# A change to a kernel

A Trainium2 kernel in raw Bass. Each change is traced through the code before it is run; then its result is given, and at the end why.

## The inputs

The reference program's inputs, by name, type and shape:

~~~text
L0_attn_a_hidden_states: float32 [2, 512, 512]
L0_attn_a_q_codes: int32 [512, 4096]
L0_attn_a_q_scales: float32 [4, 4096]
L0_attn_a_k_codes: int32 [512, 1024]
L0_attn_a_k_scales: float32 [4, 1024]
L0_attn_a_v_codes: int32 [512, 1024]
L0_attn_a_v_scales: float32 [4, 1024]
L0_attn_a_o_codes: int32 [4096, 512]
L0_attn_a_o_scales: float32 [32, 512]
L0_attn_b_Wq: float32 [512, 512]
L0_attn_b_Wk: float32 [512, 128]
L0_attn_b_Wv: float32 [512, 128]
L0_attn_b_Wo: float32 [512, 512]
L0_ffn_gate_w: float32 [8, 512]
L0_ffn_lora_A: float32 [8, 64, 512]
L0_ffn_lora_B: float32 [8, 512, 64]
~~~

## The kernel

This version passes the check below. Parts that the changes do not touch are left out, as marked.

~~~python
from contextlib import ExitStack
import numpy as np
import concourse.bass as bass
from concourse import mybir
F32 = mybir.dt.float32
F16 = mybir.dt.float16
BF16 = mybir.dt.bfloat16
I32 = mybir.dt.int32
U32 = mybir.dt.uint32
ALU = mybir.AluOpType
ACT = mybir.ActivationFunctionType
AX = mybir.AxisListType.X
P = 128
B, S, D = 2, 512, 512
TOK = B * S
NT = TOK // P
ST = S // P
KT = D // P
EPS = 1e-5
A_HEADS, KV_HEADS, A_HD = 32, 8, 128
GROUP = A_HEADS // KV_HEADS
B_HEADS, B_HD = 32, 16
B_ST = 4 * B_HD
B_VD = B_HD + 1
EXPERTS, RANK, TOP_K = 8, 64, 2
X_UP = 2.0 ** 10
# ... lines 27 to 32 stand in the diff
TRI = 10 * P
P_BLOCKS = 20
# ... lines 35 to 53 left out
RING = [("q", 2), ("cc", 6), ("oo", 3),
# ... lines 55 to 62 left out
TAIL_BANK = {3: 6, 4: 5, 5: 1, 6: 6, 7: 4}
T_OFF = {0: 0, 1: S, 3: S + 3 * P, 2: 2 * S}
LN_BANK = {0: (0, 1, 0, 1, 6, 1, 6, 6), 2: (2, 3, 2, 3, 2, 3, 2, 3)}
XN_BANK = {1: (3, 2), 3: (4, 3)}
HALF = NT // 2
GATE_BANK = [(7, 4), (5, 7)]
MT_BANK = [2, 0]
# ... lines 70 to 88 stand in the diff
W_COLS = {"lora_a": KT * EXPERTS * RANK, "lora_b": KT * D, "b_q": KT * D, "b_kv": KT * 2 * KV_HEADS * B_HD,
          "b_o": KT * D, "gate": KT * EXPERTS}
QUANT = ("q", "k", "v", "o")
QUANT_COLS = {"q": P, "k": P // 4, "v": P // 4, "o": P}
def set_place(q):
    return q % KV_HEADS, q // KV_HEADS
def step_bank(at):
# ... lines 96 to 102 left out
def ring_holder(kind, k, place):
    i = ring_place(kind, k) - 4
    while i >= -28:
        held, back = RING[i % 28], i < 0
        before = held[0] in ("cc", "oo")
# ... lines 108 to 121 left out
def build(nc, t_in, out):
    ctx = ExitStack()
    with ctx:
        def sb(name, shape, dt):
            return ctx.enter_context(nc.sbuf_tensor(name, shape, dt))
        def sem(name):
            return ctx.enter_context(nc.semaphore(name))
        banks = ctx.enter_context(nc.psum_tensor("bank", [P, 8, 512], F32))
        bank = [banks[:, i] for i in range(8)]
        x = sb("x", [P, NT, D], F32)
        xt = sb("xt", [P, 2, KT, TOK], F16)
        xt_hi, xt_lo = xt[:, 0], xt[:, 1]
# ... lines 134 to 140 stand in the diff
        cos_b = sb("cos_b", [P, ST, B_HD // 2], F32)
        sin_b = sb("sin_b", [P, ST, 2, B_HD // 2], F32)
        iota_e = sb("iota_e", [P, EXPERTS], F32)
        minus_half = sb("minus_half", [P, 1], F32)
        one = sb("one", [P, 1], F32)
# ... lines 146 to 178 left out
        smax = sb("smax", [P, 2, ST], F32)
        shift = sb("shift", [P, 2, ST], F32)
# ... lines 181 to 189 stand in the diff
        def sa(name, shape, dt):
            return a_ctx.enter_context(nc.sbuf_tensor(name, shape, dt))
# ... lines 192 to 227 left out
        qt_b = sb("qt_b", [P, B_HEADS // 2, TOK], F16)
        kt_b = sb("kt_b", [P, KV_HEADS, TOK], F16)
# ... lines 230 to 254 left out
        q_stack = staged("q_stack", [P, 2, B_HEADS * B_ST], F16)
        k_stack = staged("k_stack", [P, 2, KV_HEADS * 2 * B_ST], F16)
        stage.close()
# ... lines 258 to 263 stand in the diff
            return (s % 2, 0) if i == 3 else A_BANK[i]
        def a_rows(i, s):
# ... lines 266 to 271 left out
        d_const, d_ident, d_scale, d_out = (sem(n) for n in ("d_const", "d_ident", "d_scale", "d_out"))
        d_x = [sem(f"d_x{t}") for t in range(ST)] + [sem("d_x_rest")]
        d_raw, amaxw_done, redw, invw_done = ([sem(f"{n}{i}") for i in range(2)] for n in (
            "d_raw", "amaxw_done", "redw", "invw_done"))
        w_scaled, whi_done, wlo_done = (sem(n) for n in ("w_scaled", "whi_done", "wlo_done"))
        consts, chain, amaxq_done, redq, invq_done, eight_done, act_ready, top_done = (
            sem(n) for n in ("consts", "chain", "amaxq_done", "redq", "invq_done", "eight_done", "act_ready", "top_done"))
        ln_stat, ln_rstd, xn_ready, xt_ps, xthi_done, xt_done = (sem(n) for n in (
# ... lines 280 to 286 stand in the diff
        q_w, kv_w, o_w = sem("q_w"), sem("kv_w"), sem("o_w")
        proj_ps, proj_read, rot_ready, rothi_done, rot_done, vhi_done = (sem(n) for n in (
            "proj_ps", "proj_read", "rot_ready", "rothi_done", "rot_done", "vhi_done"))
        s_ps, smax_done, shift_done, exp_done, rsum_down, rden_done, phi_done, plo_done = (sem(n) for n in (
            "s_ps", "smax_done", "shift_done", "exp_done", "rsum_down", "rden_done", "phi_done", "plo_done"))
        d_turned, d_rows = ([sem(f"{n}{i}") for i in range(2)] for n in ("d_turned", "d_rows"))
        ctx_ps, ctxhi_done, ctx_done, o_ps, o_added = (sem(n) for n in (
            "ctx_ps", "ctxhi_done", "ctx_done", "o_ps", "o_added"))
        g_ps, dif_done, ex_done, gate_step, h_ps, h_done, hs_done, mt_ps, mthi_done, mt_done, y_ps, y_added = (
            sem(n) for n in ("g_ps", "dif_done", "ex_done", "gate_step", "h_ps", "h_done", "hs_done",
                             "mt_ps", "mthi_done", "mt_done", "y_ps", "y_added"))
# ... lines 298 to 304 stand in the diff
                             "bctxt", "bctx_ps", "bctx"))
# ... lines 306 to 327 left out
        def _(sp):
# ... lines 329 to 340 left out
            for dst, src in ((cos_b, "cos_b"), (sin_b, "sin_b")):
                sp.dma_start(dst[:], t_in[src]).then_inc(d_table, 16)
            sp.dma_start(sel_f[:], t_in["sel"]).then_inc(d_sel, 16)
            def turn_head(j, s, first):
                sp.wait_ge(plo_done, 32 * j + 4 * s + 4)
                if not (first and s < 2):
                    sp.wait_ge(ctx_ps, 8 * j + s - 1)
# ... lines 348 to 352 left out
            def turn_rows(c, t):
                sp.wait_ge(xt_done, NT * c + t + 1)
                sp.dma_start_transpose(xt[:, :, :, t * P:(t + 1) * P].rearrange("p i k n -> p (i k) n"),
                                       rows[:, t % 2].rearrange("p i n -> p (i n)")).then_inc(d_rows[t % 2], 16)
            for t in range(NT):
                turn_rows(1, t)
            def turn_stacks(t):
                ts = slice(t * P, (t + 1) * P)
                sp.wait_ge(bq_lo, t + 1)
# ... lines 362 to 369 stand in the diff
            for t in range(NT):
                sp.wait_ge(y_added, NT + B * ST + t + 1)
                sp.dma_start(o_out[:, t, :], x[:, t, :]).then_inc(d_out, 16)
            sp.wait_ge(d_out, 16 * NT)
        @block.gpsimd
        def _(pool):
            pool.memset(minus_half[:], -0.5).then_inc(consts, 1)
            pool.memset(one[:], 1.0).then_inc(consts, 1)
# ... lines 378 to 380 left out
            pool.memset(mask_w[:, 0:S - P], 0.0).then_inc(consts, 1)
# ... lines 382 to 534 left out
            def weighted(ph):
                for t in range(NT):
                    if t % HALF == 0:
                        pool.wait_ge(wfull_done, 2 * ph + t // HALF + 1)
# ... lines 539 to 541 left out
                    pool.tensor_tensor(hs[:, t % 2].rearrange("p (e r) -> p e r", e=EXPERTS),
                                       hidden[:, t].rearrange("p (e r) -> p e r", e=EXPERTS),
                                       wfull[:, t].unsqueeze(2).broadcast_to([P, EXPERTS, RANK]),
                                       ALU.mult).then_inc(hs_done, 1)
# ... lines 546 to 552 stand in the diff
                        ).then_inc(zeros_done, 1)
            pool.memset(bv[:, :, KV_HEADS * B_VD:], 0.0).then_inc(zeros_done, 1)
            weighted(0)
            for t in range(ST):
                ln_rsqrt(2, t)
# ... lines 558 to 568 stand in the diff
                pool.wait_ge(bq_mul, t + 1)
# ... lines 570 to 574 left out
            def queries_low(t):
                i2 = t % 2
# ... lines 577 to 603 stand in the diff
                block = pt[:, home:home + GROUP, T_OFF[kt]:T_OFF[kt] + P]
                pool.affine_select(block, block, [[0, GROUP], [1, P]], ALU.is_ge, 0.0, base=0, channel_multiplier=-1).then_inc(bkept, 1)
            for t in range(NT):
                queries_rot(t)
                if t:
# ... lines 609 to 622 stand in the diff
                ln_rsqrt(3, t)
            weighted(1)
        @block.scalar
        def _(act):
            def ln_hi(c, t):
                act.wait_ge(xt_ps, NT * (c // 2) + t + 1)
                act.activation(xt_hi[:, :, t * P:(t + 1) * P],
                               bank[LN_BANK[c][t]][:].rearrange("p (k n) -> p k n", k=KT),
                               ACT.Copy, scale=X_UP).then_inc(xthi_done, 1)
            def row_hi(c, t):
# ... lines 633 to 635 left out
                act.activation(rows[:, t % 2, 0], bank[XN_BANK[c][t % 2]][:], ACT.Copy, scale=X_UP).then_inc(xthi_done, 1)
# ... lines 637 to 712 left out
            def b_exps(q, which):
                home = GROUP * ((q + 1) % 2)
                if q == 1:
                    for i in range(2):
                        act.wait_ge(d_q[i], 16 * HALF)
                        act.wait_ge(d_k[i], 16 * HALF)
                for i in which:
                    act.wait_ge(bk_ps, LOADS * q + i + 1)
                    ps = key_bank(LOADS * q + i)
                    if i < 8:
                        f, part, c = i % 2, i // 2 % 2, i // 4
                        act.activation(pt[:, home + 2 * c + f, part * S:(part + 1) * S], ps, ACT.Exp,
                                       scale=c_score_b[:, 0:1]).then_inc(bexp, 1)
                    else:
                        f = i - 8
                        act.activation(pt[:, home + f:home + f + 3:2, 2 * S:TRI], ps.rearrange("p (c n) -> p c n", c=2),
                                       ACT.Exp, scale=c_score_b[:, 0:1]).then_inc(bexp, 1)
# ... lines 730 to 888 left out
            def stack_high(t):
                i2 = t % 2
                act.wait_ge(bk_mul, t + 1)
                act.activation(heads_v(bv, t), bank[6 + t % 2][:, P:2 * P].rearrange("p (h d) -> p h d", d=B_HD),
                               ACT.Copy, scale=PROJ_DN_B).then_inc(bv_done, 1)
# ... lines 894 to 896 left out
                st = q_stack[:, i2].rearrange("p (h a e d) -> p h a e d", h=B_HEADS, a=2, e=2)
                rq = rq1[:, i2].rearrange("p (h d) -> p h d", d=B_HD).unsqueeze(2)
                act.activation(st[:, :, 0], rq.broadcast_to([P, B_HEADS, 2, B_HD]), ACT.Copy).then_inc(bq_hi, 1)
                act.wait_ge(bk_rot, t + 1)
                if t >= 2:
                    act.wait_ge(d_k[t % 2], 16 * (t // 2))
# ... lines 903 to 926 stand in the diff
            m_high(NT + ST + 1, 1.0)
# ... lines 928 to 934 left out
        def _(pe):
# ... lines 936 to 939 left out
            def ln_t(c, t):
# ... lines 941 to 943 left out
                for k in range(KT):
                    mm = pe.transpose(bank[LN_BANK[c][t]][:, k * P:(k + 1) * P],
                                      xn[:, t % 2, k * P:(k + 1) * P], ident[:])
                mm.then_inc(xt_ps, 1)
            def keep_busy(k, n):
                for _ in range(n):
                    pe.matmul(bank[k][:, 0:S - P], mask_w[:, 0:P], mask_w[:, 0:S - P], start=True, stop=True)
# ... lines 951 to 962 left out
            def ring_wait(j, kind, k, place):
# ... lines 964 to 966 left out
                name, i, back = held
# ... lines 968 to 975 left out
            def project(j, kind, s, place):
# ... lines 977 to 990 left out
                if kind == "v":
                    for t in range(ST):
                        c0 = (b * ST + t) * P
                        for g in range(KT):
                            mm = three(o_ap[:, t * P:(t + 1) * P], xt_hi[:, g, c0:c0 + P], xt_lo[:, g, c0:c0 + P],
                                       wkv_hi[:, 1, g], wkv_lo[:, 1, g], g, KT)
                else:
                    for g in range(KT):
# ... lines 999 to 1001 left out
                        mm = three(o_ap[:], a_hi, a_lo, xt_hi[:, g, cols], xt_lo[:, g, cols], g, KT)
                mm.then_inc(proj_ps, 1)
            def scores(j, s, first, zeros_to=None):
# ... lines 1005 to 1011 left out
                for i in A_ORDER:
# ... lines 1013 to 1026 left out
                    mm = pe.matmul(o_ap, q_lo[:, s, qs], k_hi[:, b, 0:w], start=False, stop=True)
                    if i != 0:
                        mm.then_inc(s_ps, 1)
            def a_pv(j, kind, s, ring_j, place):
# ... lines 1031 to 1036 left out
                for kt in range(ST):
# ... lines 1038 to 1045 left out
                    mm = pe.matmul(o_ap, v_lo[:, b, vs], hi, start=False, stop=(kt == ST - 1))
                mm.then_inc(ctx_ps, 1)
            def a_out(j, half, kind, t, ring_j, place):
# ... lines 1049 to 1054 left out
                for hh in range(GROUP):
                    mm = three(bank[ring_bank(kind, t)][:], ctx_hi[:, b * GROUP + hh, ts],
                               ctx_lo[:, b * GROUP + hh, ts], wo_hi[:, half, hh], wo_lo[:, half, hh], hh, GROUP)
                mm.then_inc(o_ps, 1)
            def tail_out(t, heads):
# ... lines 1060 to 1066 left out
                for hh in heads:
                    mm = three(bank[TAIL_BANK[t]][:], ctx_hi[:, b * GROUP + hh, ts], ctx_lo[:, b * GROUP + hh, ts],
# ... lines 1069 to 1181 left out
            def turn(m, src, ready, count):
# ... lines 1183 to 1186 left out
                for k in range(KT):
                    mm = pe.transpose(bk[:, k * P:(k + 1) * P], src[:, k * P:(k + 1) * P], ident[:])
                mm.then_inc(mt_ps, 1)
            def second(m, name):
                wh = w_hi[name][:].rearrange("p (k n) -> p k n", k=KT)
                wl = w_lo[name][:].rearrange("p (k n) -> p k n", k=KT)
                pe.wait_ge(mt_done, m + 1)
                if m >= 2:
                    pe.wait_ge(y_added, m - 1)
                for k in range(KT):
                    ks = slice(k * P, (k + 1) * P)
                    mm = three(bank[y_bank(m)][:], mt_hi[:, m % 2, ks], mt_lo[:, m % 2, ks], wh[:, k], wl[:, k], k, KT)
                mm.then_inc(y_ps, 1)
            def wide(out_ap, t, name, n, ks=range(KT)):
# ... lines 1201 to 1203 left out
                for k in ks:
                    mm = three(out_ap, xt_hi[:, k, ts], xt_lo[:, k, ts], wh[:, k], wl[:, k], k, KT)
# ... lines 1206 to 1248 left out
            def b_mask(out_at):
                for n in range(2):
                    w = B_MASK_W + n * P
                    m = B_MASK + n * P // 2
                    for f in range(2):
                        rows = slice(f * P // 2, (f + 1) * P // 2)
                        mm = pe.matmul(out_at[f][:, n * P // 2:(n + 1) * P // 2], sel[rows, w:w + P],
                                       sel[rows, m:m + P // 2], start=False, stop=(n == 1))
                return mm
# ... lines 1258 to 1303 stand in the diff
                    c = step // 2
# ... lines 1305 to 1315 stand in the diff
                if first:
                    pe.wait_ge(xt_done, 2 * NT + t + 1)
                    if t >= 2:
                        pe.wait_ge(bq_mul, t - 1)
                mm = wide(bank[t % 2][:], t, "b_q", D, range(0 if first else KT // 2, KT if last else KT // 2))
                if last:
                    mm.then_inc(bq_ps, 1)
# ... lines 1323 to 1331 left out
                project_kv(t)
# ... lines 1333 to 1363 stand in the diff
                    if quad:
                        pe.wait_ge(bctx, quad)
                pe.wait_ge(bkept, ST * quad + kt + 1)
                w = S - kt * P
                for hh in range(GROUP):
                    rows = slice(hh * P // GROUP, (hh + 1) * P // GROUP)
                    mm = pe.matmul(bank[CTX_BANK][rows, kt * P:S], bv[:, b * ST + kt, j * B_VD:j * B_VD + P // GROUP],
                                   pt[:, GROUP * ((quad + 1) % 2) + hh, T_OFF[kt]:T_OFF[kt] + w], start=(kt == 0),
                                   stop=(kt == ST - 1))
                if kt == ST - 1:
                    mm.then_inc(bctxt_ps, 1)
            def b_ctx_turn(quad):
                pe.wait_ge(bctxt, quad + 1)
                for t in range(ST):
                    mm = pe.transpose(bank[CTX_BANK][:, t * P:(t + 1) * P], ctx_t[:, t * P:(t + 1) * P], ident[:])
# ... lines 1379 to 1436 stand in the diff
            turn(NT + ST, ctx_b[:, ST], bctx, SETS)
            for t in range(ST, NT):
                if t + 1 < NT:
                    turn(NT + t + 1, ctx_b[:, t + 1], bctx, SETS)
                second(NT + t, "b_o")
            experts(1)
        @block.vector
        def _(dve):
# ... lines 1445 to 1596 left out
            def w_factors(lot):
                c = slice(3 * lot, 3 * lot + 3)
# ... lines 1599 to 1601 left out
                if lot == 0:
                    dve.tensor_tensor(c_ffn[:], p["lora_a"], p["lora_b"], ALU.mult).then_inc(chain, 1)
                    dve.tensor_scalar(c_gate[:], p["gate"], 1.0 / (X_UP * W_UP), None, ALU.mult).then_inc(chain, 1)
# ... lines 1605 to 1611 stand in the diff
                dve.tensor_scalar(c_out_b[:], c_out_b[:], 1.0 / (32.0 * W_UP), None, ALU.mult).then_inc(chain, 1)
                dve.tensor_scalar(c_score_b[:, 1:2], c_score_b[:, 0:1], -k_b, None, ALU.mult).then_inc(chain, 1)
                dve.wait_ge(chain, 12)
                dve.tensor_scalar(c_score_b[:, 0:1], c_score_b[:, 0:1], k_b, None, ALU.mult).then_inc(chain, 1)
# ... lines 1616 to 1744 left out
            def step(ins):
# ... lines 1746 to 1748 left out
            pair = [P, HALF, TOP_K]
            all_e = [P, HALF, TOP_K, EXPERTS]
            def gate_choice(ph, h):
                ts = slice(h * HALF, (h + 1) * HALF)
                tiles = range(h * HALF, (h + 1) * HALF)
# ... lines 1754 to 1767 left out
            def gate_weights(ph, h):
# ... lines 1769 to 1775 left out
                dve.tensor_tensor(wfull[:, ts], chosen[:, ts, 0], chosen[:, ts, 1], ALU.add).then_inc(wfull_done, 1)
            def m_low(m, scale):
                dve.wait_ge(mthi_done, m + 1)
                dve.scalar_tensor_tensor(out=mt_lo[:, m % 2],
                                         in0=bank[MT_BANK[m % 2]][:], scalar=scale, in1=mt_hi[:, m % 2],
                                         op0=ALU.mult, op1=ALU.subtract).then_inc(mt_done, 1)
            def y_add(m, t, factor):
# ... lines 1783 to 1790 stand in the diff
                ln_stats(after, t)
            def experts(ph):
# ... lines 1793 to 1801 left out
                for t in range(NT):
                    if 0 < t < NT - 1:
                        m_low(m0 + t + 1, PROJ_DN_B)
# ... lines 1805 to 1807 left out
                    if t == NT - 1:
                        ln_norm(2, 1)
                        ln_lo(2, 0)
# ... lines 1811 to 1818 stand in the diff
            H2 = B_HD // 2
            def rope_products(src, o1, o2, t):
                heads = src.shape[1] // B_HD
                cs = cos_b[:, t % ST].unsqueeze(1)
# ... lines 1823 to 1830 left out
            def b_ctx(quad):
# ... lines 1832 to 1834 left out
                dve.reciprocal(rden_b[:], ps[:, :, :, B_HD]).then_inc(brden, 1)
                dve.wait_ge(brden, quad + 1)
                dve.tensor_tensor(ctx_b[:, b * ST:(b + 1) * ST, j * GROUP * B_HD:(j + 1) * GROUP * B_HD].rearrange(
                                      "p t (h d) -> p t h d", d=B_HD),
                                  ps[:, :, :, 0:B_HD], rden_b[:].unsqueeze(3).broadcast_to([P, ST, GROUP, B_HD]),
                                  ALU.mult).then_inc(bctx, 1)
            def b_max(q, c, i):
# ... lines 1842 to 1863 stand in the diff
                if t >= 2:
                    dve.wait_ge(bk_lo, t - 1)
                rope_products(bank[6 + t % 2][:, 0:P], rk1[:, t % 2], rk2[:, t % 2], t).then_inc(bk_mul, 1)
            dve.wait_ge(d_table, 32)
# ... lines 1868 to 1873 left out
            rope_q(NT - 2)
# ... lines 1875 to 1891 stand in the diff
                m_low(m, 1.0)
            def out_add(t):
                y_add(NT + t, t, c_out_b)
# ... lines 1895 to 1923 stand in the diff
                    row_lo(3, 0)
                    out_add(2)
            out_add(3)
# ... lines 1927 to 1945 left out
def constants():
# ... lines 1947 to 1953 left out
    idx = np.arange(0, B_HD, 2, dtype=np.float32) / np.float32(B_HD)
    freq = np.float32(1.0 / (2.0 * np.pi)) * (np.float32(theta) ** (-idx)).astype(np.float32)
    scaled = np.where(freq < lo / ctx_len, freq / np.float32(factor), freq)
    smooth = np.clip((ctx_len * freq - np.float32(lo)) / np.float32(hi - lo), 0.0, 1.0).astype(np.float32)
    mid = (1 - smooth) * (freq / np.float32(factor)) + smooth * freq
# ... lines 1959 to 1970 stand in the diff
    ahead = mask[:64, :64].astype(np.float64)
# ... lines 1972 to 1978 stand in the diff
    import concourse.bacc as bacc
    from concourse.bass_utils import run_bass_kernel_spmd
    a = {n: np.asarray(v) for n, v in inputs.items()}
    pre = "L0_attn_a_"
    tiles = lambda w: w.reshape(KT, P, -1).transpose(1, 0, 2).reshape(P, -1)
    def even_odd(w, heads):
# ... lines 1985 to 2015 left out
~~~

## The check

Each version is built for the chip and then run in the instruction-level simulator with its race detector on. The run must end, and the outputs must be finite and agree with the reference within bounds. A version can fail by a data race, a semaphore race, a deadlock, NaN or inf, wrong values, a read of memory that it has not written, or a refusal by the build. The simulator fills memory that was never written with NaN and refuses most reads of bytes that still belong to an earlier tile. The race detector takes semaphore waits and drains, with what follows from them, as order. Queue order serves between TensorE's matmuls and transposes, except in the row-tile case below; on another engine it does not order a compute instruction's write after an earlier compute instruction's read, whatever the distance. It also counts as data races, when nothing orders them, two engines on one PSUM bank and 32-partition quadrant, reads included; two matmuls from different row tiles of one tiling mode into one bank and quadrant; and two Pool instructions in which different Q7 cores both read or both write the same 16 partitions, the cores being counted from each operand's start partition. A wait on an engine's compute instruction covers its earlier compute instructions. Most reads of SBUF or PSUM bytes last written under another tensor's name are refused, padding included.

## Change 1, to the kernel above

~~~diff
--- before.py
+++ after.py
@@ -27,6 +27,7 @@
 W_UP = 2.0 ** 10
 PROJ_DN = 2.0 ** -18
 PROJ_DN_B = 2.0 ** -15
+ROPE_DN_B = 2.0 ** -17
 P_UP = 2.0 ** 15
 MASKED = -1e30
 LOWEST = -3e38
@@ -70,19 +71,17 @@
 PEAK_BANK = 5
 CTX_BANK = 5
 SETS = 2 * KV_HEADS
-B_STEPS = [(0, 0, 3), (0, 0, 2), (0, 0, 1), (0, 1, 3), (0, 1, 2), (0, 1, 1), (1, 0, 2), (1, 0, 3), (0, "max", 0),
-           (1, 0, 1), (1, 1, 3)]
-for _q in range(1, SETS):
-    B_STEPS += [(_q, 1, 2)]
-    B_STEPS += [(_q + 1, 0, 2), (_q + 1, 0, 3)] if _q + 1 < SETS else []
-    B_STEPS += [(_q, 1, 1)]
-    B_STEPS += [(_q + 1, 0, 1), (_q + 1, 1, 3)] if _q + 1 < SETS else []
-    B_STEPS += [(_q, "max", 0)]
+BOTH = 2
+SET_STEPS = ((0, 3), (0, 2), (BOTH, 1), (1, 3), (1, 2))
+B_STEPS = [(_q, _c, _i) for _q in range(SETS) for _c, _i in SET_STEPS]
 STEP_AT = {step: i for i, step in enumerate(B_STEPS)}
+LAST_OF = {0: (BOTH, 1), 1: (1, 2)}
 KEY_BANKS = (4, 6, 7)
-EARLY = 6
-B_SEL, B_MASK_W, B_MASK = 0, 2 * P, 4 * P
-B_CONSTS = 5 * P
+EARLY = 5
+B_MASK_W, B_MASK = 0, 2 * P
+B_CONSTS = 3 * P
+MAX_AT = 3 * B_HD
+MAX_DN, MAX_W = 2.0 ** -15, -2.0 ** 15
 LOADS = 10
 LOTS = (("lora_a", "gate", "lora_b"), ("b_q", "b_kv", "b_o"))
 WEIGHTS = LOTS[0] + LOTS[1]
@@ -134,7 +133,6 @@
         xn = sb("xn", [P, 2, D], F32)
         rows = sb("rows", [P, 2, 2, D], F16)
         ident = sb("ident", [P, P], F32)
-        ident_b = sb("ident_b", [P, P], BF16)
         mask_f = sb("mask_f", [P, P], F32)
         mask_w = sb("mask_w", [P, S], BF16)
         mask_b = mask_w[:, S - P:S]
@@ -181,9 +179,8 @@
         rsum = sb("rsum", [P, 2, ST], F32)
         rden = sb("rden", [P, 2, ST], F32)
         smax_b = sb("smax_b", [P, 2, 2, 2, ST], F32)
-        low_b = sb("low_b", [P, 2, 2, 2, ST], F32)
-        m_stack = sb("m_stack", [P, ST, P], BF16)
-        m_turned = sb("m_turned", [P, 2, S], BF16)
+        low_b = sb("low_b", [P, 2, 2, ST], F32)
+        max_dn = sb("max_dn", [P, 1], F32)
         sel_f = sb("sel_f", [P, B_CONSTS], F32)
         sel = sb("sel", [P, B_CONSTS], BF16)
         a_ctx = ExitStack()
@@ -258,6 +255,8 @@
         pt = sb("pt", [P, 8, TRI], F32)
         ctx_t = hs[:, 0]
         rden_b = sb("rden_b", [P, ST, GROUP], F32)
+        m_stack = sb("m_stack", [P, 2, 2, ST, P], F16)
+        m_turned = rows
         def key_bank(load):
             return bank[KEY_BANKS[load % 3]]
         def a_bank(i, s):
@@ -280,7 +279,7 @@
             "ln_stat", "ln_rstd", "xn_ready", "xt_ps", "xthi_done", "xt_done"))
         d_code = {n: sem(f"d_code_{n}") for n in ("q", "kv", "o")}
         d_wscale = {n: sem(f"d_wscale_{n}") for n in ("q", "kv", "o")}
-        wfull_done, eye_done, d_table = sem("wfull_done"), sem("eye_done"), sem("d_table")
+        wfull_done, d_table = sem("wfull_done"), sem("d_table")
         code_first, q3_32, first_32, first_hi, shift_ready = (
             sem(n) for n in ("code_first", "q3_32", "first_32", "first_hi", "shift_ready"))
         whi, w32_done, q_code, kv_code, o_code = (sem(n) for n in ("whi", "w32_done", "q_code", "kv_code", "o_code"))
@@ -298,7 +297,9 @@
         bq_ps, bkv_ps, bq_mul, bk_mul, bq_rot, bk_rot, bq_hi, bk_hi, bv_done, bq_lo, bk_lo = (
             sem(n) for n in ("bq_ps", "bkv_ps", "bq_mul", "bk_mul", "bq_rot", "bk_rot", "bq_hi", "bk_hi",
                              "bv_done", "bq_lo", "bk_lo"))
-        bkept, zeros_done, bq_once = (sem(n) for n in ("bkept", "zeros_done", "bq_once"))
+        bkept, zeros_done, stacks_set = (sem(n) for n in ("bkept", "zeros_done", "stacks_set"))
+        d_mturn = [sem(f"d_mturn{c}") for c in range(2)]
+        d_mrows = [[sem(f"d_mrows{c}{i}") for i in range(2)] for c in range(2)]
         d_q, d_k = ([sem(f"{n}{i}") for i in range(2)] for n in ("d_q", "d_k"))
         d_sel, bs_ps, bs_read, bsplit, bsplit_done, bk_ps, bexp, brden, bctxt_ps, bctxt, bctx_ps, bctx = (
             sem(n) for n in ("d_sel", "bs_ps", "bs_read", "bsplit", "bsplit_done", "bk_ps", "bexp", "brden", "bctxt_ps",
@@ -362,8 +363,27 @@
                 sp.dma_start_transpose(qt_b[:, :, ts], q_stack[:, t % 2]).then_inc(d_q[t % 2], 16)
                 sp.wait_ge(bk_lo, t + 1)
                 sp.dma_start_transpose(kt_b[:, :, ts], k_stack[:, t % 2]).then_inc(d_k[t % 2], 16)
+            def turn_max(q, c):
+                j, b = set_place(q)
+                sp.wait_ge(bsplit_done, 2 * q + c + 1)
+                if q >= 2:
+                    sp.wait_ge(d_mrows[c][q % 2], 32 * (q // 2))
+                sp.dma_start_transpose(m_turned[:, q % 2, c].rearrange("p (i n) -> p i n", n=P), m_stack[:, q % 2, c].rearrange("p i n -> p (i n)")
+                                       ).then_inc(d_mturn[c], 16)
+                sp.wait_ge(d_mturn[c], 16 * (q + 1))
+                for f in range(2):
+                    two = slice(f * P // 2 + MAX_AT, f * P // 2 + MAX_AT + 2)
+                    sp.dma_start(qt_b[two, 2 * j + c, b * S:(b + 1) * S], m_turned[two, q % 2, c]
+                                 ).then_inc(d_mrows[c][q % 2], 16)
+            sp.wait_ge(stacks_set, 2)
             for t in range(NT):
                 turn_stacks(t)
+                if t >= NT - 3:
+                    turn_max((t - NT + 3) // 2, (t - NT + 3) % 2)
+            turn_max(1, 1)
+            for q in range(2, SETS):
+                for c in range(2):
+                    turn_max(q, c)
             for t in range(NT):
                 turn_rows(3, t)
             o_out = out.rearrange("b s d -> (b s) d").rearrange("(t p) d -> p t d", p=P)
@@ -546,7 +566,8 @@
                     if ph == 0 and t in between:
                         w_low(*between[t])
             pool.wait_ge(wlo_done, 9)
-            pool.memset(m_stack[:].rearrange("p i n -> p (i n)").bitcast(F32), 0.0).then_inc(zeros_done, 1)
+            pool.memset(m_stack[:].rearrange("p k c i n -> p (k c i n)").bitcast(F32), 0.0).then_inc(zeros_done, 1)
+            pool.memset(max_dn[:], MAX_DN).then_inc(zeros_done, 1)
             pool.wait_ge(d_sel, 16)
             pool.tensor_tensor(sel[:], sel_f[:], one[:].broadcast_to([P, B_CONSTS]), ALU.mult).then_inc(zeros_done, 1)
             pool.memset(bv[:, :, 0:KV_HEADS * B_VD].rearrange("p t (h d) -> p t h d", d=B_VD)[:, :, :, B_HD:B_VD], 1.0
@@ -558,11 +579,16 @@
             for t in range(ST, NT):
                 w_low("b_o", t - ST, 4)
                 ln_rsqrt(2, t)
+            twice = float(np.full(2, MAX_W, np.float16).view(np.float32)[0])
+            pool.memset(q_stack[:].rearrange("p i n -> p (i n)").bitcast(F32).rearrange(
+                "p (g w) -> p g w", w=B_ST // 2)[:, :, MAX_AT // 2:], 0.0).then_inc(stacks_set, 1)
+            pool.memset(k_stack[:].rearrange("p i n -> p (i n)").bitcast(F32).rearrange(
+                "p (g w) -> p g w", w=B_ST // 2)[:, :, MAX_AT // 2:], twice).then_inc(stacks_set, 1)
             def keys_low(t):
                 pool.wait_ge(bk_hi, t + 1)
                 st = k_stack[:, t % 2].rearrange("p (h e a d) -> p h e a d", h=KV_HEADS, e=4, a=2)
                 rk = rk1[:, t % 2].rearrange("p (h d) -> p h d", d=B_HD).unsqueeze(2)
-                pool.tensor_tensor(st[:, :, :, 1], rk.broadcast_to([P, KV_HEADS, 4, B_HD]), st[:, :, :, 0],
+                pool.tensor_tensor(st[:, :, 0:4:2, 1], rk.broadcast_to([P, KV_HEADS, 2, B_HD]), st[:, :, 0:4:2, 0],
                                    ALU.subtract).then_inc(bk_lo, 1)
             def queries_rot(t):
                 i2 = t % 2
@@ -577,27 +603,21 @@
                 pool.wait_ge(bq_hi, t + 1)
                 st = q_stack[:, i2].rearrange("p (h a e d) -> p h a e d", h=B_HEADS, a=2, e=2)
                 pool.tensor_tensor(st[:, :, 1, 0], rq1[:, i2].rearrange("p (h d) -> p h d", d=B_HD), st[:, :, 0, 0],
-                                   ALU.subtract).then_inc(bq_once, 1)
-            def b_split(q):
-                m = smax_b[:, q % 2].rearrange("p c f i -> p i f c")
-                low = low_b[:].rearrange("p k c f i -> p k i f c")
-                term = m_stack[:].rearrange("p i (f n) -> p i f n", f=2)[:, :, :, 0:6].rearrange(
-                    "p i f (c r) -> p i f c r", r=3)
-                ones = one[:].unsqueeze(1).unsqueeze(1).broadcast_to([P, ST, 2, 2])
-                pool.wait_ge(bs_read, STEP_AT[q, 1, 1] + 1)
-                if q == 0:
-                    pool.wait_ge(zeros_done, 1)
-                else:
-                    pool.wait_ge(bs_ps, STEP_AT[q - 1, "max", 0] + 1)
-                pool.tensor_tensor(term[..., 0], m, ones, ALU.mult).then_inc(bsplit, 1)
-                pool.wait_ge(bsplit, 4 * q + 1)
-                pool.tensor_tensor(low[:, 0], m, term[..., 0], ALU.subtract).then_inc(bsplit, 1)
-                pool.wait_ge(bsplit, 4 * q + 2)
-                pool.tensor_tensor(term[..., 1], low[:, 0], ones, ALU.mult).then_inc(bsplit, 1)
-                pool.wait_ge(bsplit, 4 * q + 3)
-                pool.tensor_tensor(low[:, 1], low[:, 0], term[..., 1], ALU.subtract).then_inc(bsplit, 1)
-                pool.wait_ge(bsplit, 4 * q + 4)
-                pool.tensor_tensor(term[..., 2], low[:, 1], ones, ALU.mult).then_inc(bsplit_done, 1)
+                                   ALU.subtract).then_inc(bq_lo, 1)
+            def b_split(q, c):
+                n = 2 * q + c
+                m = smax_b[:, q % 2, c].rearrange("p f i -> p i f")
+                low = low_b[:, c].rearrange("p f i -> p i f")
+                term = m_stack[:, q % 2, c].rearrange("p i (f n) -> p i f n", f=2)[:, :, :, MAX_AT:MAX_AT + 2]
+                pool.wait_ge(bs_read, STEP_AT[(q,) + LAST_OF[c]] + 1)
+                if q >= 2:
+                    pool.wait_ge(d_mturn[c], 16 * (q - 1))
+                pool.tensor_tensor(low, m, max_dn[:].unsqueeze(1).broadcast_to([P, ST, 2]), ALU.mult).then_inc(bsplit, 1)
+                pool.wait_ge(bsplit, 2 * n + 1)
+                pool.tensor_tensor(term[..., 0], low, one[:].unsqueeze(1).broadcast_to([P, ST, 2]), ALU.mult
+                                   ).then_inc(bsplit, 1)
+                pool.wait_ge(bsplit, 2 * n + 2)
+                pool.tensor_tensor(term[..., 1], low, term[..., 0], ALU.subtract).then_inc(bsplit_done, 1)
             def b_keep(q, kt, loads):
                 pool.wait_ge(bexp, LOADS * q + loads)
                 home = GROUP * ((q + 1) % 2)
@@ -609,14 +629,21 @@
                     keys_low(t - 1)
                 keys_rot(t)
                 if t == NT - 1:
-                    b_split(0)
+                    b_split(0, 1)
                 queries_low(t)
+                if t == NT - 2:
+                    pool.wait_ge(zeros_done, 5)
+                    b_split(0, 0)
             keys_low(NT - 1)
+            b_split(1, 0)
+            b_split(1, 1)
             for q in range(SETS):
-                if q + 1 < SETS:
-                    b_split(q + 1)
+                if q + 2 < SETS:
+                    b_split(q + 2, 0)
                 b_keep(q, 0, 6)
                 b_keep(q, 1, 8)
+                if q + 2 < SETS:
+                    b_split(q + 2, 1)
                 b_keep(q, 2, LOADS)
                 b_keep(q, 3, LOADS)
             for t in range(NT):
@@ -903,24 +930,19 @@
                 st = k_stack[:, i2].rearrange("p (h e a d) -> p h e a d", h=KV_HEADS, e=4, a=2)
                 rk = rk1[:, i2].rearrange("p (h d) -> p h d", d=B_HD).unsqueeze(2)
                 act.activation(st[:, :, :, 0], rk.broadcast_to([P, KV_HEADS, 4, B_HD]), ACT.Copy).then_inc(bk_hi, 1)
-            def stack_again(t):
-                act.wait_ge(bq_once, t + 1)
-                st = q_stack[:, t % 2].rearrange("p (h a e d) -> p h a e d", h=B_HEADS, a=2, e=2)
-                act.activation(st[:, :, 1, 1], st[:, :, 1, 0], ACT.Copy).then_inc(bq_lo, 1)
             ln_hi(2, 0)
             ln_hi(2, 1)
             for t in range(NT):
                 if t + 2 < NT:
                     ln_hi(2, t + 2)
                 stack_high(t)
-                stack_again(t)
             for q in range(SETS + 2):
                 if q < SETS:
-                    b_exps(q, range(LOADS - 1))
+                    b_exps(q, range(LOADS - 2))
                 if 1 <= q <= SETS:
                     b_ctx_out(q - 1)
                 if q < SETS:
-                    b_exps(q, range(LOADS - 1, LOADS))
+                    b_exps(q, range(LOADS - 2, LOADS))
             row_hi(3, 0)
             m_high(NT + ST, 1.0)
             row_hi(3, 1)
@@ -1258,46 +1280,32 @@
             def b_scores(q, c, i):
                 j, b = set_place(q)
                 at = STEP_AT[q, c, i]
-                if j == 0 and (c, i) in ((0, 3), (0, 2)):
+                if j == 0 and i == 3 and c == 0:
                     for i2 in range(2):
                         pe.wait_ge(d_q[i2], 16 * ST // 2 * (b + 1))
                         pe.wait_ge(d_k[i2], 16 * ST // 2 * (b + 1))
                 if at >= 2:
                     pe.wait_ge(bs_read, at - 1)
-                tiles = ((2, P), (0, 0)) if i == 2 else ((i, 0),)
-                for ti, o in tiles:
+                pieces = {1: ((0, 1, 0), (1, 1, 2 * P)), 2: ((c, 2, P), (c, 0, 0)), 3: ((c, 3, 0),)}[i]
+                for pair, ti, o in pieces:
                     for f in range(2):
                         rows = slice(f * P // 2, (f + 1) * P // 2)
                         pe.matmul(bank[step_bank(at) + f][:, o:o + (ti + 1) * P],
-                                  qt_b[rows, 2 * j + c, b * S + ti * P:b * S + (ti + 1) * P],
+                                  qt_b[rows, 2 * j + pair, b * S + ti * P:b * S + (ti + 1) * P],
                                   kt_b[rows, j, b * S:b * S + (ti + 1) * P], start=True, stop=False)
                     mm = b_mask([bank[step_bank(at) + f][:, o + ti * P:o + (ti + 1) * P] for f in range(2)])
                 mm.then_inc(bs_ps, 1)
-            def b_turn_max(q):
-                at = STEP_AT[q, "max", 0]
-                pe.wait_ge(bs_read, at - 1)
-                pe.wait_ge(bsplit_done, q + 1)
-                if q == 0:
-                    pe.wait_ge(eye_done, 1)
-                for i in range(ST):
-                    mm = pe.matmul(bank[2 * (at % 2)][:, i * P:(i + 1) * P], m_stack[:, i], ident_b[:], start=True,
-                                   stop=True)
-                mm.then_inc(bs_ps, 1)
-            def key_scores(q, c, f, kt, out_ap):
+            def b_keys(q, step):
                 j, b = set_place(q)
-                rows = slice(f * P // 2, (f + 1) * P // 2)
-                pe.matmul(out_ap, kt_b[rows, j, b * S + kt * P:b * S + (kt + 1) * P],
-                          qt_b[rows, 2 * j + c, b * S + kt * P:(b + 1) * S], start=True, stop=False)
-            def less_max(q, c, f, kt, out_ap):
-                rows = slice(f * P // 2, (f + 1) * P // 2)
-                return pe.matmul(out_ap, sel[rows, c * P:(c + 1) * P], m_turned[rows, q % 2, kt * P:S], start=False,
-                                 stop=True)
-            def b_keys(q, step):
                 load = LOADS * q + 2 * step
                 heads = range(2)
                 out_at = [key_bank(load + f) for f in heads]
                 if load >= 2:
                     pe.wait_ge(bexp, load - 1)
+                if step in (0, 2):
+                    pe.wait_ge(d_mrows[step // 2][q % 2], 32 * (q // 2 + 1))
+                if load == 0:
+                    pe.wait_ge(bs_read, EARLY)
                 if step == 4:
                     pieces = ((0, 2, 0), (1, 2, 2 * P))
                 else:
@@ -1305,11 +1313,9 @@
                     pieces = ((c, 1, 0), (c, 3, 3 * P)) if step % 2 else ((c, 0, 0),)
                 for c, kt, o in pieces:
                     for f in heads:
-                        key_scores(q, c, f, kt, out_at[f][:, o:o + S - kt * P])
-                    if step == 0:
-                        pe.wait_ge(bs_read, STEP_AT[q, "max", 0] + 1)
-                    for f in heads:
-                        mm = less_max(q, c, f, kt, out_at[f][:, o:o + S - kt * P])
+                        rows = slice(f * P // 2, (f + 1) * P // 2)
+                        mm = pe.matmul(out_at[f][:, o:o + S - kt * P], kt_b[rows, j, b * S + kt * P:b * S + (kt + 1) * P],
+                                       qt_b[rows, 2 * j + c, b * S + kt * P:(b + 1) * S], start=True, stop=True)
                 mm.then_inc(bk_ps, 2)
             pe.wait_ge(wlo_done, 9 + 4 + 2)
             def project_q(t, first=True, last=True):
@@ -1333,31 +1339,28 @@
             project_q(NT - 2)
             project_kv(NT - 2)
             pe.wait_ge(xt_done, NT * 3)
-            pe.wait_ge(zeros_done, 4)
+            pe.wait_ge(zeros_done, 5)
             b_scores(0, 0, 3)
             project_q(NT - 1, last=False)
             b_scores(0, 0, 2)
-            b_scores(0, 0, 1)
+            b_scores(0, BOTH, 1)
             project_q(NT - 1, first=False)
             b_scores(0, 1, 3)
             b_scores(0, 1, 2)
             project_kv(NT - 1)
-            b_scores(0, 1, 1)
-            pe.wait_ge(bs_read, STEP_AT[0, 1, 2] + 1)
-            keep_busy(CTX_BANK, 3)
+            b_scores(1, 0, 3)
             pe.wait_ge(bq_mul, NT)
             b_scores(1, 0, 2)
+            pe.wait_ge(bs_read, EARLY)
             keep_busy(CTX_BANK, 4)
-            b_scores(1, 0, 3)
-            keep_busy(CTX_BANK, 8)
-            b_turn_max(0)
-            keep_busy(CTX_BANK, 3)
+            b_scores(1, BOTH, 1)
+            keep_busy(CTX_BANK, 6)
+            b_scores(1, 1, 3)
             pe.wait_ge(bv_done, NT)
             b_keys(0, 0)
-            b_scores(1, 0, 1)
+            b_scores(1, 1, 2)
             keep_busy(CTX_BANK, 3)
-            b_scores(1, 1, 3)
-            keep_busy(CTX_BANK, 3)
+            b_keys(0, 1)
             def b_pv(quad, kt):
                 j, b = set_place(quad)
                 if kt == 0:
@@ -1379,58 +1382,54 @@
                 mm.then_inc(bctx_ps, 1)
             for q in range(SETS + 2):
                 here = q < SETS
-                ahead = q + 1 < SETS
                 ahead2 = q + 2 < SETS
                 back = 1 <= q <= SETS
-                if ahead:
-                    b_scores(q + 1, 1, 2)
-                if q == 0:
-                    keep_busy(CTX_BANK, 3)
+                if ahead2:
+                    b_scores(q + 2, 0, 3)
                 if here and q:
                     b_keys(q, 0)
                 if q >= 2:
                     b_ctx_turn(q - 2)
-                if q == SETS - 1:
+                if q == SETS - 2:
+                    pe.wait_ge(bs_read, len(B_STEPS))
                     turn(NT, ctx_b[:, 0], bctx, KV_HEADS)
                     turn(NT + 1, ctx_b[:, 1], bctx, KV_HEADS)
                 if q == SETS + 1:
                     second(NT + 3, "b_o")
                 if ahead2:
                     b_scores(q + 2, 0, 2)
-                    b_scores(q + 2, 0, 3)
-                if here:
+                if here and q:
                     b_keys(q, 1)
                 if back:
                     b_pv(q - 1, 0)
+                if ahead2:
+                    b_scores(q + 2, BOTH, 1)
                 if here:
                     b_keys(q, 2)
-                if q == SETS - 1:
+                if q == SETS - 2:
                     pe.wait_ge(wlo_done, 9 + 4 + 2 + 4)
                     second(NT, "b_o")
-                if ahead:
-                    b_scores(q + 1, 1, 1)
+                if q == SETS - 1:
+                    second(NT + 1, "b_o")
                 if back:
                     b_pv(q - 1, 1)
+                if ahead2:
+                    b_scores(q + 2, 1, 3)
                 if here:
                     b_keys(q, 3)
                 if q == 0:
                     keep_busy(CTX_BANK, 3)
-                if ahead2:
-                    b_scores(q + 2, 0, 1)
-                    b_scores(q + 2, 1, 3)
                 if back:
                     b_pv(q - 1, 2)
+                    b_pv(q - 1, 3)
+                if ahead2:
+                    b_scores(q + 2, 1, 2)
                 if here:
                     b_keys(q, 4)
                 if q == 0:
                     keep_busy(CTX_BANK, 4)
-                if ahead:
-                    b_turn_max(q + 1)
-                if back:
-                    b_pv(q - 1, 3)
                 if q == SETS - 1:
                     turn(NT + 2, ctx_b[:, 2], bctx, KV_HEADS)
-                    second(NT + 1, "b_o")
                 if q == SETS:
                     turn(NT + 3, ctx_b[:, 3], bctx, KV_HEADS)
                     second(NT + 2, "b_o")
@@ -1605,7 +1604,7 @@
                     dve.wait_ge(chain, 7)
                     dve.tensor_scalar(c_ffn[:], c_ffn[:], 1.0 / (32.0 * W_UP), None, ALU.mult).then_inc(chain, 1)
                     return
-                k_b = float(B_HD ** -0.5) / 1024.0
+                k_b = float(B_HD ** -0.5) * PROJ_DN_B ** 2 / (1024.0 * ROPE_DN_B ** 2)
                 dve.tensor_tensor(c_score_b[:, 0:1], p["b_q"], p["b_kv"], ALU.mult).then_inc(chain, 1)
                 dve.tensor_tensor(c_out_b[:], p["b_kv"], p["b_o"], ALU.mult).then_inc(chain, 1)
                 dve.wait_ge(chain, 10)
@@ -1783,8 +1782,6 @@
                 dve.wait_ge(y_ps, m + 1)
                 dve.scalar_tensor_tensor(out=x[:, t], in0=bank[y_bank(m)][:], scalar=factor[:, 0:1], in1=x[:, t],
                                          op0=ALU.mult, op1=ALU.add).then_inc(y_added, 1)
-            def eye():
-                dve.tensor_copy(ident_b[:], ident[:]).then_inc(eye_done, 1)
             def y_stats(m, t, factor, after):
                 y_add(m, t, factor)
                 dve.wait_ge(y_added, m + 1)
@@ -1811,8 +1808,6 @@
                         ln_norm(2, 2)
                         ln_lo(2, 1)
                     y_stats(m0 + t, t, c_ffn, 2)
-                    if t == 2:
-                        eye()
                     if t == NT - 3:
                         ln_norm(2, 0)
             experts(0)
@@ -1842,22 +1837,21 @@
                 at = STEP_AT[q, c, i]
                 two = banks[:, step_bank(at):step_bank(at) + 2]
                 dve.wait_ge(bs_ps, at + 1)
-                if i == 2 and c == 0 and q >= 2:
-                    dve.wait_ge(bsplit_done, q - 1)
+                if q >= 2 and (c, i) in ((0, 3), (1, 3)):
+                    dve.wait_ge(bsplit_done, 2 * (q - 2) + 2)
                 if i == 2:
                     dve.tensor_reduce(smax_b[:, q % 2, c, :, 2], two[:, :, P:4 * P], AX, ALU.max)
                     last = dve.tensor_reduce(smax_b[:, q % 2, c, :, 0], two[:, :, 0:P], AX, ALU.max)
+                elif i == 1:
+                    last = dve.tensor_reduce(smax_b[:, q % 2, :, :, 1].rearrange("p c f -> p f c"),
+                                             two.rearrange("p f (c n) -> p f c n", c=2), AX, ALU.max)
                 else:
-                    last = dve.tensor_reduce(smax_b[:, q % 2, c, :, i], two[:, :, 0:(i + 1) * P], AX, ALU.max)
+                    last = dve.tensor_reduce(smax_b[:, q % 2, c, :, i], two, AX, ALU.max)
                 last.then_inc(bs_read, 1)
-            def b_max_out(q):
-                at = STEP_AT[q, "max", 0]
-                dve.wait_ge(bs_ps, at + 1)
-                dve.tensor_copy(m_turned[:, q % 2], bank[2 * (at % 2)]).then_inc(bs_read, 1)
             def rope_q(t):
                 dve.wait_ge(bq_ps, t + 1)
                 if t >= 2:
-                    dve.wait_ge(bq_once, t - 1)
+                    dve.wait_ge(bq_lo, t - 1)
                 rope_products(bank[t % 2][:], rq1[:, t % 2], rq2[:, t % 2], t).then_inc(bq_mul, 1)
             def rope_k(t):
                 dve.wait_ge(bkv_ps, t + 1)
@@ -1875,17 +1869,13 @@
             rope_k(NT - 2)
             b_max(0, 0, 3)
             b_max(0, 0, 2)
-            b_max(0, 0, 1)
+            b_max(0, BOTH, 1)
             rope_q(NT - 1)
             b_max(0, 1, 3)
             b_max(0, 1, 2)
             rope_k(NT - 1)
-            b_max(0, 1, 1)
-            b_max(1, 0, 2)
-            b_max(1, 0, 3)
-            b_max_out(0)
-            b_max(1, 0, 1)
-            b_max(1, 1, 3)
+            for c, i in SET_STEPS:
+                b_max(1, c, i)
             def m_both(m):
                 dve.wait_ge(mt_ps, m + 1)
                 dve.tensor_copy(mt_hi[:, m % 2], bank[MT_BANK[m % 2]][:]).then_inc(mthi_done, 1)
@@ -1895,29 +1885,22 @@
                 dve.wait_ge(y_added, NT + t + 1)
                 ln_stats(3, t)
             for q in range(SETS + 2):
-                ahead = q + 1 < SETS
                 ahead2 = q + 2 < SETS
-                if ahead:
-                    b_max(q + 1, 1, 2)
+                if ahead2:
+                    b_max(q + 2, 0, 3)
                 if q >= 2:
                     b_ctx(q - 2)
                 if ahead2:
-                    b_max(q + 2, 0, 2)
-                    b_max(q + 2, 0, 3)
-                if ahead:
-                    b_max(q + 1, 1, 1)
-                if ahead2:
-                    b_max(q + 2, 0, 1)
-                    b_max(q + 2, 1, 3)
-                if ahead:
-                    b_max_out(q + 1)
-                if q == SETS - 1:
+                    for c, i in SET_STEPS[1:]:
+                        b_max(q + 2, c, i)
+                if q == SETS - 2:
                     m_both(NT)
                     m_both(NT + 1)
+                    out_add(0)
+                if q == SETS - 1:
+                    out_add(1)
                     m_both(NT + 2)
-                    out_add(0)
                 if q == SETS:
-                    out_add(1)
                     dve.wait_ge(bexp, LOADS * SETS)
                     ln_norm(3, 0)
                     m_both(NT + 3)
@@ -1959,12 +1942,10 @@
     freq = np.where((freq >= lo / ctx_len) & (freq <= hi / ctx_len), mid, scaled).astype(np.float32)
     phase = (np.float32(2.0 * np.pi) * pos)[:, None] * freq[None, :]
     table = lambda a: np.ascontiguousarray(
-        (a.astype(np.float32) * np.float32(PROJ_DN_B)).reshape(ST, P, -1).transpose(1, 0, 2))
+        (a.astype(np.float32) * np.float32(ROPE_DN_B)).reshape(ST, P, -1).transpose(1, 0, 2))
     sin_b = table(np.concatenate([-np.sin(phase), np.sin(phase)], axis=1)).reshape(P, ST, 2, B_HD // 2)
     i = np.arange(P)
     mask = np.where(i[None, :] <= i[:, None], 0.0, MASKED).astype(np.float32)
-    pair = np.where(i % 64 < 6, i % 64 // 3, -1)
-    sel = np.repeat(-(pair[:, None] == np.arange(2)[None, :]).astype(np.float32), P, axis=1)
     eye, none = np.eye(64), np.zeros((64, 64))
     last = none.copy()
     last[63] = 1.0
@@ -1972,7 +1953,7 @@
     weights = [[eye, none], [last, eye * (1.0 - last)]]
     factors = [ahead, ahead + MASKED * last]
     half = np.concatenate([w for pair_ in weights for w in pair_] + factors, axis=1)
-    sel = np.concatenate([sel, np.tile(half, (2, 1))], axis=1).astype(np.float32)
+    sel = np.tile(half, (2, 1)).astype(np.float32)
     return {"ident": np.eye(P, dtype=np.float32), "mask": mask, "cos_a": cos_a.astype(np.float32),
             "sin_a": sin_a.astype(np.float32), "cos_b": table(np.cos(phase)), "sin_b": sin_b, "sel": sel}
 def kernel(**inputs):
~~~

### Trace

1. Hunks in order.
   - Constants: `ROPE_DN_B`; `B_STEPS` becomes five steps per set; `EARLY` 6→5; `MAX_AT`=48; `sel` narrows to 384 columns.
   - SBUF: `ident_b` goes, `low_b` shrinks, `max_dn` is new; `m_stack` becomes fp16 [P,2,2,4,128] placed after `pt`; `m_turned` aliases `rows`.
   - Semaphores: `eye_done` and `bq_once` go; `stacks_set`, `d_mturn`, `d_mrows` are new.
   - - SP: `turn_max` transposes the maxima and copies two rows for each `f` into `qt_b`.
   - Pool: stack memsets, halved `keys_low`, new `b_split(q, c)`, new loop order.
   - ACT: `stack_again` goes; the exps split at 8 instead of 9.
   - PE: new scores, keys and loop order; the max matmuls go.
   - DVE: new `b_max` order, and the output tail moves earlier.
   - Tables: rope scale and `sel`.

2. Algebra. A 64-row q stack was hi, hi, lo, lo and is now hi, hi, lo, zero. The k stack is hi, lo, hi, then fill. ACT writes k columns 0, 32, 64, 96; Pool writes `st[:, :, 0:4:2, 1]`, columns 16 and 80. Columns 48..63 and 112..127 keep the memset. `MAX_AT // 2`=24 of 32 words is exactly column 48. `twice` is 0xF800F800, finite as fp32, so both halves are -32768. Query rows 48 and 49 hold hi and lo of m·2^-15 and rows 50..63 hold 0, so the product adds -m. A residual is constant per query and cancels in the softmax. Dropping lo·lo is small. `k_b` gains 16, which matches tables that are 4 times smaller on both sides.

3. Transpose geometry. The source is [P,512] and the destination [P,4,128], the form of `turn_rows`. Column 64f+48+r lands on partition 64f+48+r, token i·128+p, and `two` names those partitions. The destination `qt_b[two, 2*j+c, b*S:(b+1)*S]` is [2,512] on both sides. It fits.

4. Does the row DMA overwrite `qt_b` while the score matmuls read it? For c=0, `bsplit_done` follows `bs_read` ≥ 3 in set 0, after (0,3), (0,2), (BOTH,1), the only readers of pair 0. For c=1 the wait is 5, after (1,2). The earlier transposes into those tokens are behind the PE's `d_q` wait: 32 at set 0, 64 at set 8. Ordered. Keys wait `d_mrows[step // 2][q % 2]` for 32(q//2+1) at steps 0 and 2; step 4 follows both.

5. Semaphore sharing. `turn_max(q,c)` for q≥2 waits 32(q//2) before it reuses the half of `m_turned`, so the two DMAs of q-2 have ended. `d_mturn[c]` is waited in full after each transpose. No early fill of a count is possible.

6. Pool hazards. `b_split(q,c)` writes `low_b[:, c]`, last read by the third instruction of `b_split(q-1,c)`, and queue order does not order that. Between them runs the other c's split: order (0,0), (0,1), (1,0), (1,1), (2,0), (2,1), .... Its wait `bsplit` ≥ 2n+1 is met by an instruction after that read and covers it. `m_stack` reuse: q=2 waits 16, the transpose of q=0. `bsplit` counts two per split, so n=3 waits 7 and 8, which is right. `zeros_done` reaches 5 (m_stack, max_dn, sel, two bv), awaited by Pool and PE.

7. `smax_b`: `b_max(q,0,3)` waits 2(q-2)+2, both splits of q-2, before any write of that half, including (BOTH,1), which writes c=1. The (BOTH,1) reduce has output [P,f,c] and input [P,f,c,256], which agree.

8. Start-up order. SP: stacks 0..5, max(0,0), stack 6, max(0,1), stack 7, max(1,0), max(1,1). max(0,0) needs Pool's split after `queries_low(6)`. `stack_high(6)` needs `d_k` 48 from stacks 0, 2, 4, already issued. max(0,1) needs a split after `keys_rot(7)`, hence `rope_k(7)`, which follows `b_max(0,1,2)`; the PE issues `project_kv(7)` before it needs any row. `stack_high(7)` needs stacks 1, 3, 5. No cycle.

9. PSUM at the early/late switch. `step_bank` is left out. Old code waited for step 4's read before `keep_busy(CTX_BANK, 3)` while step 5 was still open, which is consistent with even early steps on 4,5 and odd ones on 2,3. Step 5 then is on 2,3 and waits `bs_read` ≥ 4, so step 3 is read. Step 6 on 0,1 follows `bq_mul` NT. The new keep_busy and load 0 wait for 5, so step 4 has left bank 4. Bank 7 (load 2) follows `bv_done` and `bs_read` 8. This rests partly on an inference about the unseen lines.

10. Steady loop, q=2. PE `b_scores(4,0,3)` at 20 waits `bs_read` 19. DVE `b_max(4,0,3)` needs `bsplit_done` 6, from Pool's trip 0 after exps 8. `b_keys(2,0)` needs split(2,0), Pool trip 0. `b_pv(1,3)` needs `bkept` 8, from Pool trip 1 behind split(3,1), whose scores the PE issued in trip 1. ACT's exps 0..7 need keys 0..3, then `b_ctx_out(1)` needs `b_pv(1,3)`, which the PE issues before keys 4. No cycle. Probability halves: `b_ctx_out(q-2)` precedes the exps of q on ACT.

11. Tail. At q=14 all 80 steps are issued and `bs_read` 80 is awaited before `turn` reuses banks 2 and 0. DVE: b_ctx(12), m_both(8), m_both(9), out_add(0); PE second(8) follows in the same trip. At q=15: out_add(1) matches second(9), then m_both(10) matches turn(10). m_both(10) rewrites slot 0 after out_add(0), m_both(11) rewrites slot 1 after out_add(1). Nothing circular.

12. Aliases. `rows` is rewritten by `row_hi(3,0)` after ACT's last exp, which follows the PE waits on `d_mrows` of sets 14 and 15; DVE's `row_lo` follows `bexp` 160. The name of the tensor stays `rows`. Losing `stack_again` drops ACT's wait for `queries_low(7)`, but `keys_low(7)` was never awaited there, and set 1 waits `d_q`/`d_k` 64 before it writes the first half of `pt`.

13. Does the moved `m_stack` lie over phase A bytes still in use at the Pool memset? Its neighbours' lifetimes are in omitted lines. `bv` is memset at the same place, but that does not settle it. Space: 4096 bytes are added there, about 4.8 KiB removed from tensors that live throughout, so no growth.

14. Weighing. No printed line gives a cycle, race or wrong value. The riskiest new access is the row DMA into `qt_b` beside the score reads, closed by `pool.wait_ge(bs_read, STEP_AT[(q,) + LAST_OF[c]] + 1)`. The residual doubt is the placement of `m_stack`, a race if it fails. The forecast is a pass.

Verdict before the run: it passes the check (chance of passing: 72 in 100).

### Result

The version passed the check. It also gave the right result on a Trainium2 chip.

## Why change 1 passed

A near version failed with a semaphore race:

~~~text
SemaphoreRace: SP (I-321) increments semaphore 206:d_mrows0 from 32 to 48 and is not ordered after PE (I-6491)'s wait for it >= 32, which can be met by SP (I-303) (incremented it to 16), SP (I-304) (incremented it to 32) and also by SP (I-304) (incremented it to 32) and this update: on hardware the wait may pass after either.
~~~

From that version to this one:

~~~diff
--- before.py
+++ after.py
@@ -299,5 +299,6 @@
                              "bv_done", "bq_lo", "bk_lo"))
         bkept, zeros_done, stacks_set = (sem(n) for n in ("bkept", "zeros_done", "stacks_set"))
-        d_mturn, d_mrows = ([sem(f"{n}{i}") for i in range(2)] for n in ("d_mturn", "d_mrows"))
+        d_mturn = [sem(f"d_mturn{c}") for c in range(2)]
+        d_mrows = [[sem(f"d_mrows{c}{i}") for i in range(2)] for c in range(2)]
         d_q, d_k = ([sem(f"{n}{i}") for i in range(2)] for n in ("d_q", "d_k"))
         d_sel, bs_ps, bs_read, bsplit, bsplit_done, bk_ps, bexp, brden, bctxt_ps, bctxt, bctx_ps, bctx = (
@@ -367,5 +368,5 @@
                 sp.wait_ge(bsplit_done, 2 * q + c + 1)
                 if q >= 2:
-                    sp.wait_ge(d_mrows[c], 32 * (q - 1))
+                    sp.wait_ge(d_mrows[c][q % 2], 32 * (q // 2))
                 sp.dma_start_transpose(m_turned[:, q % 2, c].rearrange("p (i n) -> p i n", n=P), m_stack[:, q % 2, c].rearrange("p i n -> p (i n)")
                                        ).then_inc(d_mturn[c], 16)
@@ -374,5 +375,5 @@
                     two = slice(f * P // 2 + MAX_AT, f * P // 2 + MAX_AT + 2)
                     sp.dma_start(qt_b[two, 2 * j + c, b * S:(b + 1) * S], m_turned[two, q % 2, c]
-                                 ).then_inc(d_mrows[c], 16)
+                                 ).then_inc(d_mrows[c][q % 2], 16)
             sp.wait_ge(stacks_set, 2)
             for t in range(NT):
@@ -1303,5 +1304,5 @@
                     pe.wait_ge(bexp, load - 1)
                 if step in (0, 2):
-                    pe.wait_ge(d_mrows[step // 2], 32 * (q + 1))
+                    pe.wait_ge(d_mrows[step // 2][q % 2], 32 * (q // 2 + 1))
                 if load == 0:
                     pe.wait_ge(bs_read, EARLY)
~~~

The weak spot is the count that tells PE the maxima rows are in `qt_b`. In the near version each c had one semaphore. PE's wait `32 * (q + 1)` is 32 for set 0. SP I-303 and I-304 bring it to 16 and 32. I-321, the third increment and so set 1's first row copy for c=0, takes it to 48, and nothing orders that after PE I-6491's wait or after the increments of I-303 and I-304.

The message states the rule: I-303 with I-304, or I-304 with this update, can meet the wait. The skill page on DMA gives the mechanism: up to 16 engines each post +1, so a later DMA's early completions can fill an earlier DMA's count.

Now `.then_inc(d_mrows[c][q % 2], 16)` puts set 1 elsewhere, and the next user of set 0's semaphore is set 2. For c=0, its copies need `bsplit_done` 5. That needs `bs_read` 13, the read of step (2, BOTH, 1), which PE issues in trip 0 after `b_keys(0, 0)`. For c=1 they need `bs_read` 15, from (2, 1, 2), issued after `b_keys(0, 2)`. The same order holds in each trip. SP's own wait `32 * (q // 2)` also finds both copies of set q-2 complete before new ones.

The trace in hindsight. The forecast was right. Step 5 was the deciding one, and it closed "No early fill of a count is possible" from SP's own waits, which is enough. Step 4 recorded PE's wait 32(q//2+1), and SP waits for the same count before set q+2's increments. An increment ordered neither after PE's wait nor after the increments it counts, there set q+1's, is what failed the near version. The chain through `bs_read` 13 and 15 supplies a second order. Step 9 inferred the body of `step_bank`. Step 13 left open what `m_stack` lies over. The pass settles both for the checker, and the reported chip run gave the right result too.

To carry over. When a change adds repeated DMAs whose completion another engine awaits by count, check for each wait that the next increment of that same semaphore is ordered after that wait or after the increments it counts; alternating semaphores helps only if use q+2 is ordered behind the wait of q or behind the completed increments of use q.
